# A change to a kernel

A Trainium2 kernel in raw Bass. Each change is traced through the code before it is run; then its result is given, and at the end why.

## The inputs

From the reference program:

~~~python
kernel_name = 'mk_xattn_ffn_d1_seqx_r4_b780c4'
~~~

The reference program's inputs, by name, type and shape:

~~~text
x: float32 [1, 2048, 256]
ctx_1024: float32 [1, 1601, 256]
L0_xattn_Wq: float32 [256, 256]
L0_xattn_bq: float32 [256]
L0_xattn_Wk: float32 [256, 256]
L0_xattn_bk: float32 [256]
L0_xattn_Wv: float32 [256, 256]
L0_xattn_bv: float32 [256]
L0_xattn_Wo: float32 [256, 256]
L0_xattn_bo: float32 [256]
L0_ffn_w1: float32 [1024, 256]
L0_ffn_b1: float32 [1024]
L0_ffn_w2: float32 [256, 1024]
L0_ffn_b2: float32 [256]
~~~

## The kernel

This version passes the check below. Parts that the changes do not touch are left out, as marked.

~~~python
from contextlib import ExitStack
import numpy as np
import concourse.bass as bass
from concourse import mybir
F32 = mybir.dt.float32
BF16 = mybir.dt.bfloat16
F32R = mybir.dt.float32r
ALU = mybir.AluOpType
ACT = mybir.ActivationFunctionType
AX = mybir.AxisListType
P = 128
D = 256
DC = D // P
T = 2048
S = 1601
F = 1024
FB = F // P
BANK = 512
# ... lines 19 to 21 left out
PAIRS = TILES // 2
SB = -(-S // P)
S_LAST = S - (SB - 1) * P
SC = -(-S // BANK)
S_EVEN = S + S % 2
WIDTH = S // SC - S // SC % 2
CHUNKS = [(c * WIDTH, WIDTH if c < SC - 1 else S - c * WIDTH) for c in range(SC)]
QUADS = [(g, min(g + 4, SB)) for g in range(0, SB, 4)]
NT = len(QUADS)
DV = D + 1
SCALE = float(D) ** -0.5
EPS = 1e-5
LOWEST = -3.4028234e38
MAGIC = 12582912.0
# ... lines 36 to 42 stand in the diff
LAST_ROUND = PAIRS + 2
class Count:
    def __init__(self, per_round):
        self.per_round, self.before, self.loop = per_round, 0, None
    def next(self):
        n = self.before
        self.before += 1
        return n if self.loop is None else (self.loop - LOOP[0]) * self.per_round + n
# ... lines 51 to 55 left out
        self.before = self.entry + self.per_round * (LOOP[1] - LOOP[0])
def rounds(engine, do_round, counts=()):
# ... lines 58 to 67 left out
def build(nc, x, ctx, Wq, bq, Wk, bk, Wv, bv, Wo, bo, w1, b1, w2, b2, out):
    x_rows = x.rearrange("a t d -> (a t) d")
    out_rows = out.rearrange("a t d -> (a t) d")
    ctx_rows = ctx.rearrange("a s d -> (a s) d")
    with ExitStack() as stack:
        def sb(name, shape, dt=F32):
            return stack.enter_context(nc.sbuf_tensor(name, shape, dt))
        def sem(name):
            return stack.enter_context(nc.semaphore(name))
        score = [stack.enter_context(nc.psum_tensor(f"score{c}", [P, BANK], F32)) for c in range(SC)]
        turn = [stack.enter_context(nc.psum_tensor(f"turn{c}", [P, BANK], F32)) for c in range(2)]
        result = [stack.enter_context(nc.psum_tensor(f"result{c}", [P, BANK], F32)) for c in range(2)]
        prep = turn + result
        with ExitStack() as early:
            def early_sb(name, shape, dt=F32):
                return early.enter_context(nc.sbuf_tensor(name, shape, dt))
            w1_sb = early_sb("w1_sb", [P, FB, D])
            w2_sb = early_sb("w2_sb", [P, DC, F])
            W_rows = {n: early_sb(f"w_{n}", [P, DC, D]) for n in "qkvo"}
            ctx_high = early_sb("ctx_high", [P, DC, S_EVEN], F32R)
        y2 = sb("y2", [P, 2, F])
        g_usual = sb("g", [P, 2, F])
        g_last = sb("g_last", [P, 2, F])
        y1, o_sb, x2_kept, x2b = (sb(n, [P, 2, D]) for n in ("y1", "o_sb", "x2_kept", "x2b"))
        y2T = sb("y2T", [P, FB, 2 * P], BF16)
# ... lines 93 to 100 stand in the diff
        w2T = sb("w2T", [P, FB, D], BF16)
        bq_col, bk_col, bv_col = (sb(n, [P, DC]) for n in ("bq_col", "bk_col", "bv_col"))
        bo_bc = sb("bo_bc", [P, D])
        bvo_bc = sb("bvo_bc", [P, D])
        b1_bc = sb("b1_bc", [P, F])
        b2_bc = sb("b2_bc", [P, D])
        ident = sb("ident", [P, P])
        ones = sb("ones", [P, P])
        wsum = sb("wsum", [P, 2])
        wmean = sb("wmean", [P, 2])
        winv = sb("winv", [P, 2])
        minus_half = sb("minus_half", [P, 2])
        minus_one = sb("minus_one", [P, 2])
        magic_col = sb("magic_col", [P, 1])
        unmagic_col = sb("unmagic_col", [P, 1])
        ctx_low = sb("ctx_low", [P, DC, S_EVEN], F32R)
        k_high = sb("k_high", [P, DC, S_EVEN], F32R)
        with nc.sbuf_tensor("ctx_sb", [P, SB, D], F32) as ctx_sb:
            pass
        k_low = sb("k_low", [P, SB * D], F32R)[:, 0:DC * S_EVEN].rearrange("p (c s) -> p c s", c=DC)
        vo = sb("vo", [P, SB, DV])
        x_in = sb("x_in", [P, 2, D])
        ln1_part = sb("ln1_part", [P, 2, 6])
# ... lines 124 to 130 stand in the diff
        s_sb = sb("s_sb", [P, 2, S])
        cand = sb("cand", [P, 2, CAND])
# ... lines 133 to 137 left out
        doubt_row = sb("doubt_row", [P, P])
        doubtful = sb("doubtful", [1, 2], mybir.dt.int32)
        s_left = sb("s_left", [P, S])
        best_of_all = sb("best_of_all", [P, 8])
        neg_max = sb("neg_max", [P, 2])
        e_all = sb("e_all", [P, 2, S])
        pT = sb("pT", [P, SB * P])
        inv_sum = sb("inv_sum", [P, 2])
        x_res = sb("x_res", [P, 2, D])
        x2 = sb("x2", [P, 2, D])
# ... lines 148 to 151 left out
        row1 = sb("row1", [P, ROW1, 2])
        g_sq = sb("g_sq", [P, F], BF16)
# ... lines 154 to 200 stand in the diff
        def taken_out(j, u):
            left = PAIRS - 1 - j if isinstance(j, int) else PAIRS
            return j * RESULTS + (7 if left == 0 else 13 if left == 1 else 10) + u
        waits_passed = {"pool": sem("pool_waits_passed"), "dve": sem("dve_waits_passed")}
        def wait_apart(engine, semaphore, value):
            engine.wait_ge(semaphore, value)
            if not isinstance(value, int):
                engine.sem_inc(waits_passed["pool" if engine.engine == nc.gpsimd.engine else "dve"], 1)
        block = stack.enter_context(nc.Block())
        @block.sync
# ... lines 211 to 227 stand in the diff
            sp.dma_start(w2_sb[:, :, :], w2.rearrange("(c p) f -> p c f", p=P)).then_inc(wff_in, 16)
            for u in range(2):
                sp.dma_start(x_res[:, u, :], x_rows[u * P:(u + 1) * P, :]).then_inc(x_res_in[u], 16)
            def load_x(j):
                for u in range(2):
                    sp.wait_ge(xn_ready, j * 2 + u - 1)
                    sp.dma_start(x_in[:, u, :], x_rows[bass.ds((j * 2 + u) * P, P), :]).then_inc(x_in_done, 16)
            def load_residual(t, u):
                sp.wait_ge(x2_step, (t - 2) * X2S + 2)
                sp.dma_start(x_res[:, u, :], x_rows[bass.ds(t * P, P), :]).then_inc(x_res_in[u], 16)
# ... lines 238 to 252 left out
        def _(pool):
# ... lines 254 to 311 left out
            def row_scales_2(j):
# ... lines 313 to 316 left out
                def step(ins):
                    ins.then_inc(row2_step, 1)
# ... lines 319 to 321 left out
                step(pool.tensor_scalar(mean_sq, g_ssq[:, :], 1.0 / F, EPS, ALU.mult, ALU.add))
                step(pool.tensor_tensor(r, mean_sq, minus_half[:, :], ALU.pow))
                step(pool.tensor_tensor(z, r, g_max[:, :], ALU.mult))
                step(pool.tensor_scalar(step_size, z, 1e-5, 1.0 / 127.0, ALU.max, ALU.mult))
                step(pool.tensor_tensor(inverse, step_size, minus_one[:, :], ALU.pow))
# ... lines 327 to 347 stand in the diff
                if 1 <= stage and stage + 1 < PAIRS:
                    split_queries(r + 1)
# ... lines 350 to 356 stand in the diff
                    quantise_1(r - 1)
# ... lines 358 to 370 left out
        def _(act):
            def taken(n, dst, src, **how):
                act.wait_ge(prep_ready, n + 1)
                act.activation(dst, src, ACT.Identity, **how).then_inc(prep_taken, 1)
            def bank(n):
                return prep[n % 4]
            def copy_scores(t, u, c):
# ... lines 378 to 434 stand in the diff
                k = turns.before % 2
                act.wait_ge(turned, turns.next() + 1)
                src = turn[k][0:dst.shape[0], 0:cols]
                if parts > 1:
                    src = src.rearrange("p (b n) -> p b n", b=parts)
                if bias is None:
                    act.activation(dst, src, ACT.Copy).then_inc(turn_taken, 1)
                else:
                    act.activation(dst, src, ACT.Identity, bias=bias).then_inc(turn_taken, 1)
            def take_weights(q):
                lo, hi = QUADS[q]
                rows = P if hi < SB else S_LAST
                take_turn(pT[0:rows, lo * P:hi * P], (hi - lo) * P)
            def do_round(r, stage):
                if 1 <= stage < PAIRS:
                    act.wait_ge(p_ready, r * 2)
# ... lines 451 to 468 stand in the diff
                if stage >= 2:
# ... lines 470 to 472 left out
                    for u in range(2):
# ... lines 474 to 476 left out
                        act.activation(g_sq[:, :], g_of(stage - 2)[:, u, :], ACT.Square,
                                       accum_out=g_ssq[:, u:u + 1]).then_inc(g_sq_ready, 1)
# ... lines 479 to 492 left out
                if stage >= 2:
                    act.wait_ge(row2_step, (r - 1) * ROW2)
                    for u in range(2):
                        act.activation(y2[:, u, :], g_of(stage - 2)[:, u, :], ACT.Identity, scale=row2[:, 5, u:u + 1],
                                       bias=magic_col[:, 0:1]).then_inc(y2_ready, 1)
                    for u in range(2):
                        for h in range(2):
# ... lines 500 to 505 stand in the diff
            def ln1_part_stats(j):
# ... lines 507 to 513 left out
            def candidates(t, u, part=0, parts=1):
                if part == 0:
                    wait_apart(dve, s_copied, (t + 1) * SC)
# ... lines 517 to 623 left out
            def hidden(j):
                dve.wait_ge(row1_step, (j + 1) * ROW1)
                for u in range(2):
                    for h in range(2):
                        bank, _ = take_result()
                        dve.scalar_tensor_tensor(g_of(j)[:, u, h * BANK:(h + 1) * BANK], bank[:, :], row1[:, 6, u:u + 1],
                                                 b1_bc[:, h * BANK:(h + 1) * BANK], ALU.mult,
                                                 ALU.add).then_inc(result_taken, 1)
            def gelu_max(j, u):
                dve.wait_ge(g_ready, j * 2 + u + 1)
                dve.tensor_reduce(g_max[:, u:u + 1], g_of(j)[:, u, :], AX.X, ALU.max,
                                  apply_absolute_value=True).then_inc(g_max_ready, 1)
            def output(j, u):
# ... lines 637 to 640 left out
                dve.scalar_tensor_tensor(o_sb[:, u, :], bank[:, 0:D], row2[:, 6, u:u + 1],
# ... lines 642 to 695 stand in the diff
                    best_8(r * 2, 0, 0)
# ... lines 697 to 767 left out
        def _(pe):
# ... lines 769 to 787 stand in the diff
                for k, (src, at) in enumerate(blocks):
# ... lines 789 to 811 stand in the diff
                if u or not isinstance(t, int) or t > 0:
                    pe.wait_ge(s_copied, (t - 1) * SC + c + 1)
                qs, cols = slice(u * P, (u + 1) * P), slice(at, at + n)
# ... lines 815 to 881 stand in the diff
                    ins = product_of_parts(bank[0:rows, at:at + D],
# ... lines 883 to 896 stand in the diff
                k, first = turns.before % 2, turns.loop is None and turns.before < 2
                n = turns.next()
                if not first:
                    pe.wait_ge(turn_taken, n - 1)
                return turn[k]
            def result_bank():
                k, first = results.before % 2, results.loop is None and results.before < 2
# ... lines 904 to 923 left out
            def turn_y2(u, h):
                bank = turn_bank()
                for k in range(4):
                    ins = pe.transpose(bank[:, k * P:(k + 1) * P], y2[:, u, (h * 4 + k) * P:(h * 4 + k + 1) * P],
                                       ident[:, :])
                ins.then_inc(turned, 1)
            def turn_pair(src):
                bank = turn_bank()
                for c in range(DC):
                    for u in range(2):
# ... lines 934 to 949 stand in the diff
                    for c in range(DC):
                        ins = pe.matmul(bank[:, :], y1T[:, c, u * P:(u + 1) * P],
                                        w1T[:, c, h * BANK:(h + 1) * BANK], start=(c == 0), stop=(c == DC - 1))
                    ins.then_inc(result_ready, 1)
            def do_round(r, stage):
                more, before, late = stage + 1 < PAIRS, 1 <= stage <= PAIRS, stage >= 2
                front = 1 <= stage and more
# ... lines 957 to 990 stand in the diff
                if stage < PAIRS:
                    pe.wait_ge(p_ready, r * 2 + 1)
                    turn_weights(0, 0)
                    landed_0 = turned_so_far()
# ... lines 995 to 1035 left out
                if more:
                    scores(r * 2 + 3, 1, 2)
                if 1 <= stage < PAIRS:
                    pe.wait_ge(turn_taken, y1_landed)
                    up(0)
                if more:
# ... lines 1042 to 1047 stand in the diff
def kernel(**inputs):
    from concourse import bacc
# ... lines 1050 to 1060 left out
~~~

## The check

Each version is built for the chip and then run in the instruction-level simulator with its race detector on. The run must end, and the outputs must be finite and agree with the reference within bounds. A version can fail by a data race, a semaphore race, a deadlock, NaN or inf, wrong values, a read of memory that it has not written, or a refusal by the build. The simulator fills memory that was never written with NaN and refuses most reads of bytes that still belong to an earlier tile.

## Change 1, to the kernel above

~~~diff
--- before.py
+++ after.py
@@ -36,7 +36,9 @@
 PIECE = 50
 PIECES = S // PIECE
 CAND = 8 * PIECES
-TURNS = 1 + 2 + NT + 4 + 1 + NT
+TURNS = 1 + NT + 4 + 1 + NT
+WEIGHT_TURNS = 8
+CTX_PIECE = 4
 RESULTS = 1 + 1 + 2 + 4
 ROW1, ROW2, X2S = 7, 7, 5
 LOOP = (2, PAIRS - 2)
@@ -93,8 +95,11 @@
         y1T = sb("y1T", [P, DC, 2 * P], BF16)
         def g_of(j):
             return g_last if isinstance(j, int) and j == PAIRS - 1 else g_usual
-        WT = {n: sb(f"wt_{n}", [P, DC, D]) for n in "qo"}
-        wk_high, wk_low = (sb(n, [P, DC, D], F32R) for n in ("wk_high", "wk_low"))
+        wo_T = sb("wo_T", [P, DC, D])
+        wq_sum, wq_shift = (sb(n, [P, DC]) for n in ("wq_sum", "wq_shift"))
+        wkq_high, wkq_low = (sb(n, [P, DC, D], F32R) for n in ("wkq_high", "wkq_low"))
+        k_bias = sb("k_bias", [P, DC])
+        abs_spare = sb("abs_spare", [P, FB * D], BF16)
         wvo_high, wvo_low = (sb(n, [P, DC, D], F32R) for n in ("wvo_high", "wvo_low"))
         bv_bc = sb("bv_bc", [P, DC, P])
         w1T = sb("w1T", [P, DC, F], BF16)
@@ -124,7 +129,6 @@
         ln1_mv = sb("ln1_mv", [P, 2, 2])
         ln1_r = sb("ln1_r", [P, 2, 2])
         xn = sb("xn", [P, 2, D])
-        xnT = sb("xnT", [P, DC, 2 * P])
         q_full = sb("q_full", [P, DC, 2 * P])
         q_high = sb("q_high", [P, DC, 2 * P], F32R)
         q_low = sb("q_low", [P, DC, 2 * P], F32R)
@@ -154,47 +158,51 @@
         g_ssq = sb("g_ssq", [P, 2])
         g_max = sb("g_max", [P, 2])
         row2 = sb("row2", [P, ROW2, 2])
-        wqk_in, wvo_in, wff_in, bqk_in, bias_in = (sem(n) for n in ("wqk_in", "wvo_in", "wff_in", "bqk_in", "bias_in"))
-        ctx_in = [sem("ctx_in_0"), sem("ctx_in_1")]
+        wq_in, wk_in, wvo_in, bqk_in, bias_in = (sem(n) for n in ("wq_in", "wk_in", "wvo_in", "bqk_in", "bias_in"))
+        wff_in = sem("wff_in")
+        ctx_in = [sem(f"ctx_in_{k}") for k in range(-(-SB // CTX_PIECE))]
         x_in_done, stored = sem("x_in_done"), sem("stored")
         x_res_in = [sem("x_res_in_0"), sem("x_res_in_1")]
         bv_spread, doubt_cleared = sem("bv_spread"), sem("doubt_cleared")
         const_ready, ident_ready = sem("const_ready"), sem("ident_ready")
         prep_ready, prep_taken = sem("prep_ready"), sem("prep_taken")
         wsum_ready, ternary_ready, wscale_step = sem("wsum_ready"), sem("ternary_ready"), sem("wscale_step")
+        ternary_step = sem("ternary_step")
         ln1_step, ln1_row, xn_ready, q_high_ready = sem("ln1_step"), sem("ln1_row"), sem("xn_ready"), sem("q_high_ready")
-        wk_low_ready, ctx_low_ready, wvo_low_ready = sem("wk_low_ready"), sem("ctx_low_ready"), sem("wvo_low_ready")
-        k_low_ready, q_low_ready, first_q_ready = sem("k_low_ready"), sem("q_low_ready"), sem("first_q_ready")
+        wq_step, wkq_low_ready = sem("wq_step"), sem("wkq_low_ready")
+        ctx_low_ready, wvo_low_ready = sem("ctx_low_ready"), sem("wvo_low_ready")
+        k_low_ready, q_low_ready = sem("k_low_ready"), sem("q_low_ready")
         s_ready, s_copied, cand_ready, max_ready = sem("s_ready"), sem("s_copied"), sem("cand_ready"), sem("max_ready")
         topk_step, settle_step, general_step = sem("topk_step"), sem("settle_step"), sem("general_step")
         e_ready, masked, p_ready = sem("e_ready"), sem("masked"), sem("p_ready")
-        turned, turn_taken, xn_turned = sem("turned"), sem("turn_taken"), sem("xn_turned")
+        turned, turn_taken = sem("turned"), sem("turn_taken")
         result_ready, result_taken = sem("result_ready"), sem("result_taken")
         x2_step, xb_ready, bo_ready = sem("x2_step"), sem("xb_ready"), sem("bo_ready")
         row1_step, y1_ready, x2b_ready = sem("row1_step"), sem("y1_ready"), sem("x2b_ready")
         x2_kept_ready = sem("x2_kept_ready")
         g_ready, g_sq_ready, g_max_ready = sem("g_ready"), sem("g_sq_ready"), sem("g_max_ready")
         row2_step, y2_ready = sem("row2_step"), sem("y2_ready")
-        JOB_WQK = 0
-        JOB_CTX = JOB_WQK + 2
         NCTX = -(-SB // 2)
-        JOB_Q0 = JOB_CTX + NCTX
-        JOB_K = JOB_Q0 + 2
-        JOB_MEAN = JOB_K + SC * DC
-        JOB_WO = JOB_MEAN + 1
-        JOB_Q1 = JOB_WO + 1
-        JOB_WVO = JOB_Q1 + 2
-        JOB_BVO = JOB_WVO + 1
-        JOB_VO = JOB_BVO + 1
-        JOB_W1 = JOB_VO + NCTX
-        JOB_W2 = JOB_W1 + 4
-        PREPS = JOB_W2 + 4
+        def ctx_jobs(c):
+            first, last = (0 if k < 0 else -(-(CHUNKS[k][0] + CHUNKS[k][1]) // (2 * P)) for k in (c - 1, c))
+            return range(first, last)
+        JOBS = [("wkq", 0), ("k_bias", 0)]
+        for c in range(SC):
+            JOBS += [("ctx", k) for k in ctx_jobs(c)]
+            if c == 1:
+                JOBS += [("q", 0)]
+            JOBS += [("k", c * DC + o) for o in range(DC)]
+        JOBS += [("wo", 0), ("wvo", 0), ("bvo", 0), ("mean", 0), ("q", 1)] + [("vo", k) for k in range(NCTX)]
+        NUMBER = {job: n for n, job in enumerate(JOBS)}
+        PREPS = len(JOBS)
         def taken_before(n):
-            return n - (n > JOB_Q0 + 1) - (n > JOB_MEAN) - (n > JOB_Q1 + 1)
+            return n - (n > NUMBER["mean", 0])
+        def taken_with(kind, k=0):
+            return taken_before(NUMBER[kind, k] + 1)
         def taken_queries(j):
             if isinstance(j, int) and j == 2:
-                return NT + 3 + DC
-            return NT + (2 * NT + 2 + DC) + (j - 3) * TURNS + 3 + DC
+                return NT + WEIGHT_TURNS + 1
+            return NT + WEIGHT_TURNS + 1 + NT + NT + 1 + (j - 3) * TURNS + 1
         def taken_h(j, u):
             last = isinstance(j, int) and j == PAIRS - 1
             return j * RESULTS + (2 if last else 5) + 2 * u
@@ -211,17 +219,16 @@
         def _(sp):
             def w_load(n, W, s):
                 sp.dma_start(W_rows[n][:, :, :], W.rearrange("(c p) d -> p c d", p=P)).then_inc(s, 16)
-            w_load("k", Wk, wqk_in)
-            w_load("q", Wq, wqk_in)
-            full = SB - 1
-            half = full // 2
-            sp.dma_start(ctx_sb[:, 0:half, :],
-                         ctx_rows[0:half * P, :].rearrange("(b p) d -> p b d", p=P)).then_inc(ctx_in[0], 16)
+            w_load("q", Wq, wq_in)
+            w_load("k", Wk, wk_in)
             for u in range(2):
                 sp.dma_start(x_in[:, u, :], x_rows[u * P:(u + 1) * P, :]).then_inc(x_in_done, 16)
-            sp.dma_start(ctx_sb[:, half:full, :],
-                         ctx_rows[half * P:full * P, :].rearrange("(b p) d -> p b d", p=P)).then_inc(ctx_in[1], 16)
-            sp.dma_start(ctx_sb[0:S_LAST, full, :], ctx_rows[full * P:S, :]).then_inc(ctx_in[1], 16)
+            full = SB - 1
+            for k in range(full // CTX_PIECE):
+                lo, hi = k * CTX_PIECE, (k + 1) * CTX_PIECE
+                sp.dma_start(ctx_sb[:, lo:hi, :],
+                             ctx_rows[lo * P:hi * P, :].rearrange("(b p) d -> p b d", p=P)).then_inc(ctx_in[k], 16)
+            sp.dma_start(ctx_sb[0:S_LAST, full, :], ctx_rows[full * P:S, :]).then_inc(ctx_in[full // CTX_PIECE], 16)
             w_load("v", Wv, wvo_in)
             w_load("o", Wo, wvo_in)
             sp.dma_start(w1_sb[:, :, :], w1.rearrange("(b p) d -> p b d", p=P)).then_inc(wff_in, 16)
@@ -327,21 +334,31 @@
                 step(pool.tensor_tensor(sc, inverse, r, ALU.mult))
                 step(pool.tensor_scalar(dq, step_size, wmean[:, 1:2], None, ALU.mult))
             def split_queries(j):
-                pool.wait_ge(q_high_ready, (j + 1) * DC)
+                pool.wait_ge(q_high_ready, j + 1)
                 if isinstance(j, int) and j <= 1:
-                    pool.wait_ge(first_q_ready, (j + 1) * DC)
+                    pool.wait_ge(prep_taken, taken_with("q", j))
                 else:
                     pool.wait_ge(turn_taken, taken_queries(j))
                 pool.tensor_tensor(q_low[:, :, :], q_full[:, :, :], q_high[:, :, :],
                                    ALU.subtract).then_inc(q_low_ready, 1)
+            def ternary(k, w):
+                pool.tensor_scalar(w[:, :, :], w[:, :, :], winv[:, k:k + 1], MAGIC, ALU.mult,
+                                   ALU.add).then_inc(ternary_step, 1)
+                pool.wait_ge(ternary_step, k + 1)
+                pool.tensor_scalar(w[:, :, :], w[:, :, :], MAGIC + 1.0, MAGIC - 1.0, ALU.min,
+                                   ALU.max).then_inc(ternary_ready, 1)
             normalise(0)
             split_queries(0)
+            pool.wait_ge(bias_in, 4 * 16)
+            for c in range(DC):
+                pool.tensor_scalar(bv_bc[:, c, :], ones[:, :], bv_col[:, c:c + 1], None, ALU.mult).then_inc(bv_spread, 1)
             normalise(1)
+            pool.wait_ge(prep_taken, taken_with("bvo"))
+            pool.tensor_tensor(bo_bc[:, :], bo_bc[:, :], bvo_bc[:, :], ALU.add).then_inc(bo_ready, 1)
             split_queries(1)
             pool.wait_ge(wscale_step, 2)
-            pool.wait_ge(bias_in, 4 * 16)
-            pool.wait_ge(prep_taken, taken_before(JOB_BVO + 1))
-            pool.tensor_tensor(bo_bc[:, :], bo_bc[:, :], bvo_bc[:, :], ALU.add).then_inc(bo_ready, 1)
+            ternary(0, w1_sb)
+            ternary(1, w2_sb)
             pool.wait_ge(bo_ready, 1)
             residual(0, 0)
             def do_round(r, stage):
@@ -350,7 +367,8 @@
                 if stage >= 2:
                     move_residual(r - 2)
                 if stage + 2 < PAIRS:
-                    pool.wait_ge(xn_turned, r + 1)
+                    if stage == 0:
+                        pool.wait_ge(prep_taken, taken_with("q", 1))
                     normalise(r + 2)
                 if stage == PAIRS:
                     row_scales_1(r - 1)
@@ -378,57 +396,74 @@
                 at, n = CHUNKS[c]
                 act.wait_ge(s_ready, t * SC + c + 1)
                 act.activation(s_sb[:, u, at:at + n], score[c][:, 0:n], ACT.Copy).then_inc(s_copied, 1)
-            def take_queries(o, src, taken):
-                act.activation(q_high[:, o, :], src, ACT.Identity, bias=bq_col[:, o:o + 1]).then_inc(q_high_ready, 1)
-                act.activation(q_full[:, o, :], src, ACT.Identity, bias=bq_col[:, o:o + 1]).then_inc(taken, 1)
-            for column, b in ((bk_col, bk), (bq_col, bq)):
+            for column, b in ((bq_col, bq), (bk_col, bk)):
                 act.dma_start(column[:, :], b.rearrange("(c p) -> p c", p=P),
                               allow_slow_non_contiguous=True).then_inc(bqk_in, 16)
             act.wait_ge(const_ready, 6)
-            for k, w in enumerate((wk_high, WT["q"])):
-                taken(JOB_WQK + k, w[:, :, :], bank(JOB_WQK + k)[:, :].rearrange("p (c o) -> p c o", c=DC))
-            for k in range(NCTX):
-                n = min(2 * P, S - 2 * k * P)
-                src = bank(JOB_CTX + k)[:, :].rearrange("p (c s) -> p c s", c=DC)[:, :, 0:n]
-                taken(JOB_CTX + k, ctx_high[:, :, 2 * k * P:2 * k * P + n], src)
-            act.wait_ge(bqk_in, 2 * 16)
-            def take_first(n, j):
-                taken(n, xnT[:, :, :], bank(n)[:, :].rearrange("p (c t) -> p c t", c=DC))
-                act.wait_ge(prep_ready, n + 2)
+            n = NUMBER["wkq", 0]
+            taken(n, wkq_high[:, :, :], bank(n)[:, :].rearrange("p (c o) -> p c o", c=DC))
+            n = NUMBER["k_bias", 0]
+            taken(n, k_bias[:, :], bank(n)[:, 0:DC])
+            def take_context(k):
+                at = 2 * k * P
+                n = min(2 * P, S - at)
+                src = bank(NUMBER["ctx", k])[:, :].rearrange("p (c s) -> p c s", c=DC)[:, :, 0:n]
+                taken(NUMBER["ctx", k], ctx_high[:, :, at:at + n], src)
+            def take_keys(c, o):
+                at, n = CHUNKS[c]
+                job = NUMBER["k", c * DC + o]
+                taken(job, k_high[:, o, at:at + n], bank(job)[:, 0:n], bias=k_bias[:, o:o + 1])
+            def high_queries(src):
+                act.activation(q_high[:, :, :], src, ACT.Identity, bias=ones[:, 0:1]).then_inc(q_high_ready, 1)
+            def full_queries(src, taken):
+                act.activation(q_full[:, :, :], src, ACT.Identity, bias=ones[:, 0:1]).then_inc(taken, 1)
+            def take_first(j):
+                n = NUMBER["q", j]
+                src = bank(n)[:, :].rearrange("p (c t) -> p c t", c=DC)
+                act.wait_ge(prep_ready, n + 1)
                 if j:
                     act.wait_ge(q_low_ready, j)
-                for o in range(DC):
-                    take_queries(o, bank(n + 1)[:, o * 2 * P:(o + 1) * 2 * P], first_q_ready)
+                high_queries(src)
+                full_queries(src, prep_taken)
+            def sum_weights(k, w):
+                act.activation(abs_spare[:, :], w[:, :, :].rearrange("p a b -> p (a b)"), ACT.Abs,
+                               accum_out=wsum[:, k:k + 1]).then_inc(wsum_ready, 1)
             def exp_all(t, u):
                 act.wait_ge(max_ready, t + 1)
                 act.activation(e_all[:, u, :], s_sb[:, u, :], ACT.Exp, bias=neg_max[:, u:u + 1],
                                scale=SCALE).then_inc(e_ready, 1)
-            take_first(JOB_Q0, 0)
-            for k in range(SC * DC):
-                (at, n), o = CHUNKS[k // DC], k % DC
-                taken(JOB_K + k, k_high[:, o, at:at + n], bank(JOB_K + k)[:, 0:n], bias=bk_col[:, o:o + 1])
             for c in range(SC):
-                copy_scores(0, 0, c)
+                for k in ctx_jobs(c):
+                    take_context(k)
+                if c == 0:
+                    act.wait_ge(prep_taken, taken_with("k_bias"))
+                if c == 1:
+                    take_first(0)
+                for o in range(DC):
+                    take_keys(c, o)
+                if c:
+                    copy_scores(0, 0, c - 1)
+            copy_scores(0, 0, SC - 1)
+            act.wait_ge(wff_in, 32)
+            sum_weights(0, w1_sb)
+            act.wait_ge(wsum_ready, 1)
+            sum_weights(1, w2_sb)
+            n = NUMBER["wo", 0]
+            taken(n, wo_T[:, :, :], bank(n)[:, :].rearrange("p (c o) -> p c o", c=DC))
+            n = NUMBER["wvo", 0]
+            taken(n, wvo_high[:, :, :], bank(n)[:, :].rearrange("p (c o) -> p c o", c=DC))
+            n = NUMBER["bvo", 0]
+            taken(n, bvo_bc[:, :], bank(n)[:, 0:D])
             for c in range(SC):
                 copy_scores(1, 1, c)
-            taken(JOB_WO, WT["o"][:, :, :], bank(JOB_WO)[:, :].rearrange("p (c o) -> p c o", c=DC))
-            take_first(JOB_Q1, 1)
-            taken(JOB_WVO, wvo_high[:, :, :], bank(JOB_WVO)[:, :].rearrange("p (c o) -> p c o", c=DC))
-            taken(JOB_BVO, bvo_bc[:, :], bank(JOB_BVO)[:, 0:D])
+            exp_all(0, 0)
+            take_first(1)
             for k in range(NCTX):
-                if k == 1:
-                    exp_all(0, 0)
                 nb = min(2, SB - 2 * k)
                 rows = P if 2 * k + nb < SB else S_LAST
-                taken(JOB_VO + k, vo[0:rows, 2 * k:2 * k + nb, 0:D],
-                      bank(JOB_VO + k)[0:rows, 0:nb * D].rearrange("p (b d) -> p b d", b=nb))
-            for k in range(4):
-                b = k % 2 * 4
-                taken(JOB_W1 + k, w1T[:, k // 2, b * P:(b + 4) * P], bank(JOB_W1 + k)[:, :], bias=unmagic_col[:, 0:1])
-            for k in range(4):
-                c, b = k // 2, k % 2 * 4
-                taken(JOB_W2 + k, w2T[:, b:b + 4, c * P:(c + 1) * P],
-                      bank(JOB_W2 + k)[:, :].rearrange("p (b o) -> p b o", b=4), bias=unmagic_col[:, 0:1])
+                n = NUMBER["vo", k]
+                taken(n, vo[0:rows, 2 * k:2 * k + nb, 0:D],
+                      bank(n)[0:rows, 0:nb * D].rearrange("p (b d) -> p b d", b=nb))
             exp_all(1, 1)
             turns = Count(TURNS)
             def take_turn(dst, cols, parts=1, bias=None):
@@ -451,18 +486,17 @@
                     for c in range(SC):
                         copy_scores(r * 2 + 1, 1, c)
                 if 1 <= stage and stage + 1 < PAIRS:
-                    take_turn(xnT[:, :, :], 2 * D, DC)
+                    k = turns.before % 2
+                    act.wait_ge(turned, turns.next() + 1)
+                    act.wait_ge(q_low_ready, r + 1)
+                    src = turn[k][:, :].rearrange("p (c t) -> p c t", c=DC)
+                    high_queries(src)
+                    full_queries(src, turn_taken)
                 if 1 <= stage <= PAIRS:
                     take_weights(0)
                     take_weights(1)
                 if 1 <= stage < PAIRS:
                     exp_all(r * 2, 0)
-                if 1 <= stage and stage + 1 < PAIRS:
-                    act.wait_ge(q_low_ready, r + 1)
-                    for o in range(DC):
-                        k = turns.before % 2
-                        act.wait_ge(turned, turns.next() + 1)
-                        take_queries(o, turn[k][:, 0:2 * P], turn_taken)
                 if 1 <= stage <= PAIRS:
                     take_weights(2)
                     take_weights(3)
@@ -500,6 +534,13 @@
                             take_turn(y2T[:, h * 4:h * 4 + 4, u * P:(u + 1) * P], BANK, 4, unmagic_col[:, 0:1])
                 if 1 <= stage < PAIRS:
                     take_turn(y1T[:, :, :], 2 * D, DC, unmagic_col[:, 0:1])
+                if stage == 0:
+                    for k in range(4):
+                        b = k % 2 * 4
+                        take_turn(w1T[:, k // 2, b * P:(b + 4) * P], BANK, bias=unmagic_col[:, 0:1])
+                    for k in range(4):
+                        c, b = k // 2, k % 2 * 4
+                        take_turn(w2T[:, b:b + 4, c * P:(c + 1) * P], BANK, 4, unmagic_col[:, 0:1])
             rounds(act, do_round, [turns])
         @block.vector
         def _(dve):
@@ -642,54 +683,56 @@
                                          x2b[:, u, :], ALU.mult, ALU.add).then_inc(result_taken, 1)
             dve.memset(doubt[:, :], 0.0).then_inc(doubt_cleared, 1)
             dve.wait_ge(doubt_cleared, 1)
+            dve.wait_ge(wq_in, 16)
+            dve.tensor_reduce(wq_sum[:, :], W_rows["q"][:, :, :], AX.X, ALU.add).then_inc(wq_step, 1)
+            dve.wait_ge(bqk_in, 2 * 16)
+            dve.wait_ge(wq_step, 1)
+            dve.tensor_tensor(wq_shift[:, :], bq_col[:, :], wq_sum[:, :], ALU.subtract).then_inc(wq_step, 1)
+            dve.wait_ge(wq_step, 2)
+            dve.tensor_scalar(wq_shift[:, :], wq_shift[:, :], 1.0 / D, None, ALU.mult).then_inc(wq_step, 1)
+            dve.wait_ge(wq_step, 3)
+            for o in range(DC):
+                dve.tensor_scalar(W_rows["q"][:, o, :], W_rows["q"][:, o, :], wq_shift[:, o:o + 1], None,
+                                  ALU.add).then_inc(wq_step, 1)
             ln1_part_stats(0)
             ln1_stats(0)
             dve.wait_ge(const_ready, 6)
             for part in (ctx_high, ctx_low):
                 dve.memset(part[:, :, S:S_EVEN].bitcast(F32), 0.0).then_inc(ctx_low_ready, 1)
+            for part in (k_high, k_low):
+                dve.memset(part[:, :, S:S_EVEN].bitcast(F32), 0.0).then_inc(k_low_ready, 1)
             def leave_low(n, low, high, bank, ready):
                 dve.wait_ge(prep_taken, taken_before(n + 1))
                 dve.tensor_tensor(low, bank, high, ALU.subtract).then_inc(ready, 1)
             def two_chunks(n, width=D):
                 return prep[n % 4][:, :].rearrange("p (c o) -> p c o", c=DC)[:, :, 0:width]
-            leave_low(JOB_WQK, wk_low[:, :, :], wk_high[:, :, :], two_chunks(JOB_WQK), wk_low_ready)
-            for k in range(NCTX):
-                at, n = 2 * k * P, min(2 * P, S - 2 * k * P)
-                leave_low(JOB_CTX + k, ctx_low[:, :, at:at + n], ctx_high[:, :, at:at + n],
-                          two_chunks(JOB_CTX + k, n), ctx_low_ready)
-            for part in (k_high, k_low):
-                dve.memset(part[:, :, S:S_EVEN].bitcast(F32), 0.0).then_inc(k_low_ready, 1)
-            dve.wait_ge(bqk_in, 2 * 16)
-            for k in range(SC * DC):
-                (at, n), o = CHUNKS[k // DC], k % DC
-                dve.wait_ge(prep_taken, taken_before(JOB_K + k + 1))
-                dve.scalar_tensor_tensor(k_low[:, o, at:at + n], prep[(JOB_K + k) % 4][:, 0:n], bk_col[:, o:o + 1],
-                                         k_high[:, o, at:at + n], ALU.add, ALU.subtract).then_inc(k_low_ready, 1)
-            dve.wait_ge(bias_in, 4 * 16)
-            for c in range(DC):
-                dve.tensor_scalar(bv_bc[:, c, :], ones[:, :], bv_col[:, c:c + 1], None, ALU.mult).then_inc(bv_spread, 1)
+            n = NUMBER["wkq", 0]
+            leave_low(n, wkq_low[:, :, :], wkq_high[:, :, :], two_chunks(n), wkq_low_ready)
+            dve.wait_ge(prep_taken, taken_with("k_bias"))
+            for c in range(SC):
+                for k in ctx_jobs(c):
+                    at = 2 * k * P
+                    n = min(2 * P, S - at)
+                    leave_low(NUMBER["ctx", k], ctx_low[:, :, at:at + n], ctx_high[:, :, at:at + n],
+                              two_chunks(NUMBER["ctx", k], n), ctx_low_ready)
+                at, n = CHUNKS[c]
+                for o in range(DC):
+                    job = NUMBER["k", c * DC + o]
+                    dve.wait_ge(prep_taken, taken_before(job + 1))
+                    dve.scalar_tensor_tensor(k_low[:, o, at:at + n], prep[job % 4][:, 0:n], k_bias[:, o:o + 1],
+                                             k_high[:, o, at:at + n], ALU.add, ALU.subtract).then_inc(k_low_ready, 1)
             ln1_part_stats(1)
             ln1_stats(1)
-            dve.wait_ge(wff_in, 32)
-            for k, w in enumerate((w1_sb, w2_sb)):
-                dve.tensor_reduce(wsum[:, k:k + 1], w[:, :, :], AX.XY, ALU.add,
-                                  apply_absolute_value=True).then_inc(wsum_ready, 1)
             candidates(0, 0)
             best_8(0, 0, 0)
-            dve.wait_ge(prep_ready, JOB_MEAN + 1)
-            dve.tensor_scalar(wmean[:, :], prep[JOB_MEAN % 4][:, 0:2], 1.0 / (D * F), 1e-5,
+            n = NUMBER["wvo", 0]
+            leave_low(n, wvo_low[:, :, :], wvo_high[:, :, :], two_chunks(n), wvo_low_ready)
+            n = NUMBER["mean", 0]
+            dve.wait_ge(prep_ready, n + 1)
+            dve.tensor_scalar(wmean[:, :], prep[n % 4][:, 0:2], 1.0 / (D * F), 1e-5,
                               ALU.mult, ALU.max).then_inc(wscale_step, 1)
             dve.wait_ge(wscale_step, 1)
             dve.reciprocal(winv[:, :], wmean[:, :]).then_inc(wscale_step, 1)
-            dve.wait_ge(wscale_step, 2)
-            for k, w in enumerate((w1_sb, w2_sb)):
-                dve.tensor_scalar(w[:, :, :], w[:, :, :], winv[:, k:k + 1], MAGIC, ALU.mult,
-                                  ALU.add).then_inc(wscale_step, 1)
-                dve.wait_ge(wscale_step, 3 + k)
-                dve.tensor_scalar(w[:, :, :], w[:, :, :], MAGIC + 1.0, MAGIC - 1.0, ALU.min,
-                                  ALU.max).then_inc(ternary_ready, 1)
-                if k == 0:
-                    leave_low(JOB_WVO, wvo_low[:, :, :], wvo_high[:, :, :], two_chunks(JOB_WVO), wvo_low_ready)
             def do_round(r, stage):
                 attention, x2_now, late = stage < PAIRS, 1 <= stage <= PAIRS, 2 <= stage
                 if 1 <= stage < PAIRS:
@@ -769,19 +812,17 @@
             def prep_bank(n):
                 if n >= 4:
                     pe.wait_ge(prep_taken, taken_before(n - 3))
-                if n - 4 == JOB_WQK:
-                    pe.wait_ge(wk_low_ready, 1)
-                if JOB_CTX <= n - 4 < JOB_Q0:
-                    pe.wait_ge(ctx_low_ready, n - 4 - JOB_CTX + 1 + 2)
-                if n - 4 == JOB_WVO:
-                    pe.wait_ge(wvo_low_ready, 1)
-                if JOB_K <= n - 4 < JOB_MEAN:
-                    pe.wait_ge(k_low_ready, n - 4 - JOB_K + 1 + 2)
-                if n - 4 in (JOB_Q0 + 1, JOB_Q1 + 1):
-                    for q_ready in (q_high_ready, first_q_ready):
-                        pe.wait_ge(q_ready, DC if n - 4 < JOB_Q1 else 2 * DC)
-                if n - 4 == JOB_MEAN:
-                    pe.wait_ge(wscale_step, 1)
+                    kind, k = JOBS[n - 4]
+                    if kind == "wkq":
+                        pe.wait_ge(wkq_low_ready, 1)
+                    if kind == "ctx":
+                        pe.wait_ge(ctx_low_ready, k + 1 + 2)
+                    if kind == "k":
+                        pe.wait_ge(k_low_ready, k + 1 + 2)
+                    if kind == "wvo":
+                        pe.wait_ge(wvo_low_ready, 1)
+                    if kind == "mean":
+                        pe.wait_ge(wscale_step, 1)
                 return prep[n % 4]
             def prep_turn(n, blocks):
                 bank = prep_bank(n)
@@ -789,23 +830,23 @@
                     rows = src.shape[0]
                     ins = pe.transpose(bank[:, at:at + rows], src, ident[0:rows, 0:rows])
                 ins.then_inc(prep_ready, 1)
-            def weights_T(n, name):
-                prep_turn(n, [(W_rows[name][:, o, c * P:(c + 1) * P], c * D + o * P)
-                              for c in range(DC) for o in range(DC)])
             def product_of_parts(out, factors):
                 steps = [(a, b) for ah, al, bh, bl in factors for a, b in ((al, bh), (ah, bl), (ah, bh))]
                 for i, (a, b) in enumerate(steps):
                     ins = pe.matmul(out, a, b, start=(i == 0), stop=(i == len(steps) - 1))
                 return ins
-            def project_keys():
-                for k in range(SC * DC):
-                    (at, n), o = CHUNKS[k // DC], k % DC
-                    n += n % 2
-                    ws, cols = slice(o * P, (o + 1) * P), slice(at, at + n)
-                    bank = prep_bank(JOB_K + k)
+            def project_keys(c):
+                at, n = CHUNKS[c]
+                n += n % 2
+                cols = slice(at, at + n)
+                for o in range(DC):
+                    ws = slice(o * P, (o + 1) * P)
+                    bank = prep_bank(NUMBER["k", c * DC + o])
+                    pe.wait_ge(wkq_low_ready, 1)
+                    pe.wait_ge(ctx_low_ready, ctx_jobs(c).stop + 2)
                     product_of_parts(
-                        bank[:, 0:n], [(wk_high[:, c, ws], wk_low[:, c, ws], ctx_high[:, c, cols], ctx_low[:, c, cols])
-                                       for c in range(DC)]).then_inc(prep_ready, 1)
+                        bank[:, 0:n], [(wkq_high[:, j, ws], wkq_low[:, j, ws], ctx_high[:, j, cols], ctx_low[:, j, cols])
+                                       for j in range(DC)]).then_inc(prep_ready, 1)
             def scores(t, u, c):
                 at, n = CHUNKS[c]
                 n += n % 2
@@ -815,67 +856,72 @@
                 product_of_parts(
                     score[c][:, 0:n], [(q_high[:, k, qs], q_low[:, k, qs], k_high[:, k, cols], k_low[:, k, cols])
                                        for k in range(DC)]).then_inc(s_ready, 1)
-            pe.wait_ge(ident_ready, 2)
-            pe.wait_ge(wqk_in, 32)
-            weights_T(JOB_WQK, "k")
-            weights_T(JOB_WQK + 1, "q")
-            for k in range(NCTX):
-                if k == 0:
-                    pe.wait_ge(ctx_in[0], 16)
-                if k == (SB - 1) // 2 // 2:
-                    pe.wait_ge(ctx_in[1], 32)
+            def turn_context(k):
+                pe.wait_ge(ctx_in[2 * k // CTX_PIECE], 16)
                 blocks = []
                 for b in range(2 * k, min(2 * k + 2, SB)):
                     rows = P if b < SB - 1 else S_LAST
                     blocks += [(ctx_sb[0:rows, b, c * P:(c + 1) * P], c * D + (b - 2 * k) * P) for c in range(DC)]
-                prep_turn(JOB_CTX + k, blocks)
-            def first_queries(n, j):
+                prep_turn(NUMBER["ctx", k], blocks)
+            def first_queries(j):
                 pe.wait_ge(xn_ready, (j + 1) * 2)
-                prep_turn(n, [(xn[:, u, c * P:(c + 1) * P], c * D + u * P) for c in range(DC) for u in range(2)])
-                bank = prep_bank(n + 1)
-                pe.wait_ge(prep_taken, taken_before(n + 1))
-                if j:
-                    pe.sem_inc(xn_turned, 1)
+                prep_turn(NUMBER["q", j], [(xn[:, u, c * P:(c + 1) * P], c * D + u * P)
+                                           for c in range(DC) for u in range(2)])
+            pe.wait_ge(ident_ready, 2)
+            pe.wait_ge(wk_in, 16)
+            pe.wait_ge(wq_step, 3 + DC)
+            bank = prep_bank(NUMBER["wkq", 0])
+            for j in range(DC):
                 for o in range(DC):
-                    for c in range(DC):
-                        ins = pe.matmul(bank[:, o * 2 * P:(o + 1) * 2 * P], WT["q"][:, c, o * P:(o + 1) * P],
-                                        xnT[:, c, :], start=(c == 0), stop=(c == DC - 1))
-                ins.then_inc(prep_ready, 1)
-            first_queries(JOB_Q0, 0)
-            pe.wait_ge(ctx_low_ready, NCTX + 2)
-            project_keys()
-            pe.wait_ge(q_low_ready, 1)
+                    ins = pe.matmul(bank[:, j * D:(j + 1) * D], W_rows["k"][:, o, j * P:(j + 1) * P], W_rows["q"][:, o, :],
+                                    start=(o == 0), stop=(o == DC - 1))
+            ins.then_inc(prep_ready, 1)
+            bank = prep_bank(NUMBER["k_bias", 0])
+            pe.wait_ge(bqk_in, 2 * 16)
+            for j in range(DC):
+                for o in range(DC):
+                    ins = pe.matmul(bank[:, j:j + 1], W_rows["q"][:, o, j * P:(j + 1) * P], bk_col[:, o:o + 1],
+                                    start=(o == 0), stop=(o == DC - 1))
+            ins.then_inc(prep_ready, 1)
+            for c in range(SC):
+                for k in ctx_jobs(c):
+                    turn_context(k)
+                if c == 1:
+                    first_queries(0)
+                project_keys(c)
+                if c == 1:
+                    pe.wait_ge(q_high_ready, 1)
+                    pe.wait_ge(q_low_ready, 1)
+                if c:
+                    pe.wait_ge(k_low_ready, c * DC + 2)
+                    scores(0, 0, c - 1)
             pe.wait_ge(k_low_ready, SC * DC + 2)
-            for c in range(SC):
-                scores(0, 0, c)
+            scores(0, 0, SC - 1)
+            pe.wait_ge(wvo_in, 32)
+            prep_turn(NUMBER["wo", 0], [(W_rows["o"][:, o, c * P:(c + 1) * P], c * D + o * P)
+                                        for c in range(DC) for o in range(DC)])
+            pe.wait_ge(prep_taken, taken_with("wo"))
+            bank = prep_bank(NUMBER["wvo", 0])
+            for i in range(DC):
+                for c in range(DC):
+                    ins = pe.matmul(bank[:, i * D:(i + 1) * D], W_rows["v"][:, c, i * P:(i + 1) * P], wo_T[:, c, :],
+                                    start=(c == 0), stop=(c == DC - 1))
+            ins.then_inc(prep_ready, 1)
+            bank = prep_bank(NUMBER["bvo", 0])
+            pe.wait_ge(bv_spread, DC)
+            for c in range(DC):
+                ins = pe.matmul(bank[:, 0:D], bv_bc[:, c, :], wo_T[:, c, :], start=(c == 0), stop=(c == DC - 1))
+            ins.then_inc(prep_ready, 1)
             pe.wait_ge(wsum_ready, 2)
             pe.wait_ge(const_ready, 6)
-            pe.matmul(prep_bank(JOB_MEAN)[:, 0:2], ones[:, :], wsum[:, :], start=True, stop=True).then_inc(prep_ready, 1)
+            pe.matmul(prep_bank(NUMBER["mean", 0])[:, 0:2], ones[:, :], wsum[:, :], start=True,
+                      stop=True).then_inc(prep_ready, 1)
             for c in range(SC):
                 scores(1, 1, c)
-            pe.wait_ge(wvo_in, 32)
-            weights_T(JOB_WO, "o")
-            first_queries(JOB_Q1, 1)
-            pe.wait_ge(prep_taken, taken_before(JOB_WO + 1))
-            bank = prep_bank(JOB_WVO)
-            for i in range(DC):
-                for c in range(DC):
-                    ins = pe.matmul(bank[:, i * D:(i + 1) * D], W_rows["v"][:, c, i * P:(i + 1) * P], WT["o"][:, c, :],
-                                    start=(c == 0), stop=(c == DC - 1))
-            ins.then_inc(prep_ready, 1)
-            bank = prep_bank(JOB_BVO)
-            pe.wait_ge(bv_spread, DC)
-            for c in range(DC):
-                ins = pe.matmul(bank[:, 0:D], bv_bc[:, c, :], WT["o"][:, c, :], start=(c == 0), stop=(c == DC - 1))
-            ins.then_inc(prep_ready, 1)
-            pe.wait_ge(q_high_ready, 2 * DC)
-            pe.wait_ge(q_low_ready, 2)
-            for c in range(SC):
-                scores(2, 0, c)
-            pe.wait_ge(prep_taken, taken_before(JOB_WVO + 1))
+            first_queries(1)
             pe.wait_ge(wvo_low_ready, 1)
             for k in range(NCTX):
-                bank = prep_bank(JOB_VO + k)
+                bank = prep_bank(NUMBER["vo", k])
                 for b in range(2 * k, min(2 * k + 2, SB)):
                     rows = min(P, S_EVEN - b * P)
                     at, cols = (b - 2 * k) * D, slice(b * P, b * P + rows)
@@ -883,14 +929,10 @@
                                 [(ctx_high[:, c, cols], ctx_low[:, c, cols], wvo_high[:, c, :], wvo_low[:, c, :])
                                  for c in range(DC)])
                 ins.then_inc(prep_ready, 1)
-            pe.wait_ge(ternary_ready, 1)
-            for k in range(4):
-                c, b = k // 2, k % 2 * 4
-                prep_turn(JOB_W1 + k, [(w1_sb[:, b + i, c * P:(c + 1) * P], i * P) for i in range(4)])
-            pe.wait_ge(ternary_ready, 2)
-            for k in range(4):
-                c, b = k // 2, k % 2 * 4
-                prep_turn(JOB_W2 + k, [(w2_sb[:, c, (b + i) * P:(b + i + 1) * P], i * P) for i in range(4)])
+            pe.wait_ge(q_high_ready, 2)
+            pe.wait_ge(q_low_ready, 2)
+            for c in range(SC):
+                scores(2, 0, c)
             pe.wait_ge(prep_taken, taken_before(PREPS))
             turns, results = Count(TURNS), Count(RESULTS)
             def turn_bank():
@@ -934,16 +976,14 @@
                         ins = pe.transpose(bank[:, c * D + u * P:c * D + (u + 1) * P], src[:, u, c * P:(c + 1) * P],
                                            ident[:, :])
                 ins.then_inc(turned, 1)
+            def turn_rows(blocks):
+                bank = turn_bank()
+                for i, src in enumerate(blocks):
+                    ins = pe.transpose(bank[:, i * P:(i + 1) * P], src, ident[:, :])
+                ins.then_inc(turned, 1)
             def turned_so_far():
                 n = turns.before
                 return n if turns.loop is None else (turns.loop - LOOP[0]) * TURNS + n
-            def queries(o, xn_landed):
-                bank = turn_bank()
-                pe.wait_ge(turn_taken, xn_landed)
-                for c in range(DC):
-                    ins = pe.matmul(bank[:, 0:2 * P], WT["q"][:, c, o * P:(o + 1) * P], xnT[:, c, :],
-                                    start=(c == 0), stop=(c == DC - 1))
-                ins.then_inc(turned, 1)
             def up(u):
                 for h in range(2):
                     bank = result_bank()
@@ -957,34 +997,23 @@
                 if front:
                     pe.wait_ge(xn_ready, (r + 2) * 2)
                     turn_pair(xn)
-                    xn_landed = turned_so_far()
                 if before:
                     pe.wait_ge(p_ready, r * 2)
                     turn_weights(1, 0)
                     landed_0 = turned_so_far()
                     turn_weights(1, 1)
                     landed_1 = turned_so_far()
-                if front:
-                    queries(0, xn_landed)
-                if before:
                     bank = result_bank()
                     weighted(bank, 0, landed_0)
-                if front:
-                    queries(1, xn_landed)
-                    pe.sem_inc(xn_turned, 1)
-                    pe.wait_ge(q_high_ready, (r + 1) * DC + 1)
-                if before:
                     turn_weights(1, 2)
                     landed_2 = turned_so_far()
                     weighted(bank, 1, landed_1)
-                if front:
-                    pe.wait_ge(q_high_ready, (r + 2) * DC)
-                if before:
                     turn_weights(1, 3)
                     landed_3 = turned_so_far()
                     weighted(bank, 2, landed_2)
                     weighted(bank, 3, landed_3).then_inc(result_ready, 1)
                 if front:
+                    pe.wait_ge(q_high_ready, r + 2)
                     pe.wait_ge(q_low_ready, r + 2)
                     for c in range(SC):
                         scores(r * 2 + 2, 0, c)
@@ -1042,6 +1071,13 @@
                     scores(r * 2 + 3, 1, 3)
                 if 1 <= stage < PAIRS:
                     up(1)
+                if stage == 0:
+                    pe.wait_ge(ternary_ready, 1)
+                    for k in range(4):
+                        turn_rows([w1_sb[:, k % 2 * 4 + i, k // 2 * P:(k // 2 + 1) * P] for i in range(4)])
+                    pe.wait_ge(ternary_ready, 2)
+                    for k in range(4):
+                        turn_rows([w2_sb[:, k // 2, (k % 2 * 4 + i) * P:(k % 2 * 4 + i + 1) * P] for i in range(4)])
             rounds(pe, do_round, [turns, results])
 _INS = ["x", "ctx_1024", "L0_xattn_Wq", "L0_xattn_bq", "L0_xattn_Wk", "L0_xattn_bk", "L0_xattn_Wv", "L0_xattn_bv",
         "L0_xattn_Wo", "L0_xattn_bo", "L0_ffn_w1", "L0_ffn_b1", "L0_ffn_w2", "L0_ffn_b2"]
~~~

### Trace

1. Hunks, in order.
 - Constants: TURNS drops by two, WEIGHT_TURNS and CTX_PIECE appear.
 - Tensors: WT, wk_*, xnT go; wo_T, wq_sum, wq_shift, wkq_*, k_bias, abs_spare arrive.
 - Semaphores: wq_in and wk_in split, ctx_in becomes a list of four, ternary_step, wq_step and wkq_low_ready are new, xn_turned and first_q_ready go. JOBS/NUMBER replace the JOB_ numbers.
 - SP: ctx_sb is loaded in four-block pieces.
 - Pool: bv_bc, both ternary passes, new waits around normalise.
 - ACT: chunkwise context and keys, queries taken as xn+1, |w| sums, weight turns moved to round 0.
 - DVE: Wq shift, the k_low memsets moved earlier, k_low written chunk by chunk.
 - PE: wkq and k_bias products, chunkwise turn_context/project_keys, scores in between, turn_rows.

2. Job numbers. S=1601 gives SB=13, SC=4, WIDTH=400, chunks 400, 400, 400, 401. ctx_jobs are {0,1}, {2,3}, {4}, {5,6}. JOBS: wkq 0, k_bias 1, ctx0-1 2-3, k0-1 4-5, ctx2-3 6-7, q0 8, k2-3 9-10, ctx4 11, k4-5 12-13, ctx5-6 14-15, k6-7 16-17, wo 18, wvo 19, bvo 20, mean 21, q1 22, vo 23-29. ACT takes them in this order without mean, so `taken_with("q", 1)` = 23-1 = 22 matches. The counting holds.

3. Is the algebra right? W' = Wq + (bq - rowsum)/D, applied to xn+1, gives Wq·xn + rowsum + shift·sum(xn) + bq - rowsum. A normalised row sums to about 0, leaving Wq·xn + bq. wkq puts the context dimension on partitions and the xn dimension on the free axis, as `wkq_high[:, j, ws]` needs for lhsT. k_bias = Wq'^T·bk. This agrees.

4. Who protects xn once xn_turned is gone? In rounds from stage 1, `split_queries(r + 1)` waits on turn_taken covering the xn turn before `normalise(r + 2)`. Stage 0 waits `taken_with("q", 1)`. normalise(1) follows split_queries(0), which waits on q0. Closed.

5. Do the early tensors still have their bytes? w1_sb, w2_sb, W_rows and ctx_high occupy 8192+8192+8192+12816 = 37392 bytes. y2 through y1T laid over them total 8192·3+2048·4+4096+1024 = 37888, so wo_T and the new tensors begin beyond. w1_sb and w2_sb are now read in round 0. g (over w2_sb) is first written by `hidden`, which needs results that PE makes after turn_rows; matmuls complete in program order, as the Trainium skill's TensorE page says. Closed.

6. Do bv_bc reads of ones on Pool have an order? split_queries(0) waits prep_taken, which ACT raises after `act.wait_ge(const_ready, 6)`. bias_in at 64 covers bv_col. Closed.

7. The other overlay is ctx_sb and k_low. `with nc.sbuf_tensor("ctx_sb", [P, SB, D], F32) as ctx_sb: pass` releases 13·256·4 = 13312 bytes per partition, and the next allocation `k_low = sb("k_low", [P, SB * D], F32R)` has exactly that size and takes the same place. ctx_sb block b is elements 256b to 256b+255. In k_low's view `(c s)` with s of 1602, chunk o=0 starts at element 0 and o=1 at element 1602. These lines stand outside the diff.

8. What kept them apart before? PE turned all NCTX context jobs, and DVE passed all seven leave_low calls, before `for part in (k_high, k_low): dve.memset(...)` and before any k_low write. Each leave_low waited on prep_taken, hence on the transposes reading ctx_sb. That order was the guard.

9. The new memset comes directly after the ctx_high/ctx_low memsets, behind `dve.wait_ge(const_ready, 6)`, wq_step and the LN statistics. It writes k_low elements 1601 and 1602+1601 = 3203. Element 1601 lies in ctx_sb block 6 (1536-1791), column 65. Element 3203 lies in block 12 (3072-3327), column 131. Block 6 is filled by SP's DMA piece k=1 (blocks 4-7, `ctx_in[1]`) and block 12 by the last DMA (`ctx_in[3]`). Does DVE wait on either ctx_in? No printed DVE wait names ctx_in, and const_ready, wq_in, bqk_in and the x_in chain say nothing of the context DMAs. A later DMA or transpose has no wait on k_low_ready either: turn_context(3) waits only ctx_in[1], and prep_bank(7) waits ctx_low_ready through ctx1. So a DVE write and a DMA write touch the same bytes with nothing between them.

10. The main writes, first trip c=0. After ctx0 and ctx1, project_keys(0) makes jobs 4 and 5. DVE writes `k_low[:, 0, 0:400]`, elements 0-399, over blocks 0 and 1, already turned. It then writes `k_low[:, 1, 0:400]`, elements 1602-2001, over blocks 6 and 7. Those belong to ctx job 3 (number 7), which PE turns in trip c=1. prep_bank(7) requires jobs up to 3 only, while the DVE write follows job 5. PE's transpose of blocks 6 and 7 and DVE's write are therefore unordered.

11. Middle and last trips. c=1 writes o=1 elements 2002-2401, blocks 7-9, against ctx job 4 (blocks 8, 9). c=2 writes 2402-2801, blocks 9 and 10, against ctx job 5 (blocks 10, 11). c=3 turns ctx5 and ctx6 before its own keys, so it is clean. The overlap repeats in three of four trips; depending on timing, contexts also get low-part values.

12. Bank release after q: high_queries and full_queries both read one bank. In rounds, turn_weights(1, 1) reuses it with only turn_taken awaited, and vo3 (job 26, bank 2) reuses q1's bank before `pe.wait_ge(q_high_ready, 2)`. ACT is a strict FIFO by the Trainium skill's PSUM page, but whether its later completion orders the earlier read is not stated there. This stays a lesser suspicion.

13. Weighing. Liveness counts close, and no build limit is exceeded by the printed sizes. The first thing met is the overlay: DVE's early k_low memsets against the ctx_sb DMAs, then k_low chunk writes against pending ctx_sb transposes. No wait orders either pair on any schedule. With the race detector on, the forecast is a data race in SBUF, ahead of any wrong values it would cause.

Verdict before the run: it fails with a data race (chance of passing: 4 in 100).

### Result

The version failed with a data race.

~~~text
RaceCondition: Single-core race (core 0)
WRITE(k_low) without proper synchronization with prior op WRITE(ctx_sb) that updates ctx_in_1 to 16, but this WRITE only waited on ctx_in_1 >= 0. The prior op is SDMA packets on HWDGE queue of SP (qSPDynamicHW) engines 0,1,2,3,4,5,6,7,8,9,10,11,12,13,14,15 (#5 on engine 0).
Prior Instruction I-57 :  SP DMACopy out=[dt.float32@ctx_sb_set+1024:[[3328, 128], [256, 4], [1, 256]]] in=[dt.float32@in_ctx_1024_set+131072:[[256, 128], [32768, 4], [1, 256]]] queue=qSPDynamicHW mode=Copy oob_is_err=True cce_op=AluOpType.bypass single_packet=False ant_dge_precooked=True  update:S[ctx_in_1]+=16
Current Instruction I-1105 : DVE Memset out=[dt.float32@k_low_set+1601:[[3328, 128], [1602, 2]]] mode=Const constant=0  update:S[k_low_ready]++1
  Fil
~~~

## Trying a fix

Step 9 found it: I-1105, the DVE memset at `k_low_set+1601`, meets I-57, SP's piece from element 1024, without `ctx_in_1`. Moving `ctx_sb` beneath `e_all` and `pT` also cures step 10. Step 12's banks lost their `q_high_ready` guards likewise; both return.

~~~diff
--- before.py
+++ after.py
@@ -121,6 +121,4 @@
         ctx_low = sb("ctx_low", [P, DC, S_EVEN], F32R)
         k_high = sb("k_high", [P, DC, S_EVEN], F32R)
-        with nc.sbuf_tensor("ctx_sb", [P, SB, D], F32) as ctx_sb:
-            pass
         k_low = sb("k_low", [P, SB * D], F32R)[:, 0:DC * S_EVEN].rearrange("p (c s) -> p c s", c=DC)
         vo = sb("vo", [P, SB, DV])
@@ -145,4 +143,6 @@
         best_of_all = sb("best_of_all", [P, 8])
         neg_max = sb("neg_max", [P, 2])
+        with nc.sbuf_tensor("ctx_sb", [P, SB, D], F32) as ctx_sb:
+            pass
         e_all = sb("e_all", [P, 2, S])
         pT = sb("pT", [P, SB * P])
@@ -814,4 +814,6 @@
                     pe.wait_ge(prep_taken, taken_before(n - 3))
                     kind, k = JOBS[n - 4]
+                    if kind == "q":
+                        pe.wait_ge(q_high_ready, k + 1)
                     if kind == "wkq":
                         pe.wait_ge(wkq_low_ready, 1)
@@ -1002,4 +1004,6 @@
                     turn_weights(1, 0)
                     landed_0 = turned_so_far()
+                    if front:
+                        pe.wait_ge(q_high_ready, r + 2)
                     turn_weights(1, 1)
                     landed_1 = turned_so_far()
~~~

`exp_all(0, 0)` and `take_weights` follow every `take_context` on ACT, so the new overlay is written only after the transposes have read `ctx_sb`. Its 13312 bytes fit under 12808 + 6656, so the peak should not grow. The added waits precede nothing ACT needs for `high_queries`. An early write of `e_all` or `pT` in left-out lines, or wrong values hidden by the race, remain the risks. Chance of passing: 77 in 100.

The patched version passed the check.

The run confirms that the repaired version passes, and nothing was run on a chip. Moving `ctx_sb` cures the fault: its loads and transposes no longer share bytes with `k_low`, and the chunkwise order of the change stays. The two `q_high_ready` waits went in with the move, so no run shows that they are needed; `full_queries`, already awaited for both banks, follows `high_queries` on ACT.

## Why change 1 failed

The rule is that a write over bytes which a DMA also writes must be ordered against that DMA: either before it is issued, or after its data has landed, for instance by a wait for its semaphore's full count or by a chain of waits that starts from it. The Trainium skill's DMA page says data has landed only at the full increment. Before the change the chain ran from `ctx_in` through PE's transposes and `prep_taken` to the seven `leave_low` calls for the context, ahead of every `k_low` write; the early memset stands outside it.

A chip could be harmed too, depending on timing: a memset that lands between a block's load and its transpose zeroes context values, and chunk writes overwrite blocks not yet turned.

The trace in hindsight. The forecast was right, and step 9 decided it.

One sentence in step 9 is too broad: "A later DMA or transpose has no wait on k_low_ready either". That holds for the DMAs and `turn_context(3)`. PE, however, waits `k_low_ready` >= 3 in `prep_bank(8)`, and >= 4 in `prep_bank(9)` and before `scores(0, 0, 0)`, all before `turn_context(4)`.

Steps 10 and 11 recount correctly, but the message names only the memset, so no run showed their races. On step 12's doubt about PSUM bank release: the patched version adds waits there, and no message named those banks.

To carry over. When a change moves writes to a buffer earlier or interleaves them chunk by chunk, check whether it shares bytes with a released buffer. Map each early write, padding memsets included, to the old buffer's blocks, and find the wait, direct or through other engines, that puts the write after each block's load and last read.
